# Attention operands: one merged key stack, a shift row inside the max scores, fewer and wider q/k part DMAs, and a re-timed side-work schedule

A Trainium2 kernel in raw Bass, reviewed for correctness before it was run.

## The reference

~~~python
import numpy as np
import jax
import jax.numpy as jnp
def _softmax(x, axis=-1):
    return jax.nn.softmax(x, axis=axis)
def _gelu(x):
    return jax.nn.gelu(x, approximate=True)
def _silu(x):
    return jax.nn.silu(x)
def _sigmoid(x):
    return jax.nn.sigmoid(x)
def _layernorm(x, axis=-1, eps=1e-05):
    m = jnp.mean(x, axis=axis, keepdims=True)
    v = jnp.var(x, axis=axis, keepdims=True)
    return (x - m) / jnp.sqrt(v + eps)
def _scatter_add(tgt, idx, src, axis=0):
    return tgt.at[idx].add(src)
def _segment_sum(src, seg, n):
    return jax.ops.segment_sum(src, seg, n)
kernel_name = 'mk_macaron_d1_jaxref_r8_fc5962'
def setup_inputs(seed: int=0):
    np.random.seed(seed)
    _w = jnp.asarray
    def _L0_attn_setup():
        import jax, jax.numpy as jnp
        import numpy as np
        B, S, D, H = (2, 256, 128, 16)
        HD = D // H
        MAX_BIAS = 8.0
        def _alibi_bias(T, Sk, dtype):
            slopes = (2.0 ** (-MAX_BIAS / H)) ** jnp.arange(1, H + 1, dtype=dtype)
            qpos = jnp.arange(T)[:, None]
            kpos = jnp.arange(Sk)[None, :]
            rel = -jnp.abs(kpos - qpos).astype(dtype)
            return slopes[:, None, None] * rel[None]
        key = jax.random.key(seed)
        ks = jax.random.split(key, 5)
        sc = 1.0 / np.sqrt(D)
        return {'x': jax.random.normal(ks[0], (B, S, D), jnp.float32), 'Wq': jax.random.normal(ks[1], (D, D), jnp.float32) * sc, 'bq': jnp.zeros((D,), jnp.float32), 'Wk': jax.random.normal(ks[2], (D, D), jnp.float32) * sc, 'bk': jnp.zeros((D,), jnp.float32), 'Wv': jax.random.normal(ks[3], (D, D), jnp.float32) * sc, 'bv': jnp.zeros((D,), jnp.float32), 'Wo': jax.random.normal(ks[4], (D, D), jnp.float32) * sc, 'bo': jnp.zeros((D,), jnp.float32)}
    _L0_attn_in = _L0_attn_setup()
    def _L0_ffn_setup():
        import jax, jax.numpy as jnp
        import numpy as np
        B, T, D, E, TOP_K = (4, 512, 128, 8, 2)
        CAPACITY_FACTOR = 1.5
        key = jax.random.key(seed)
        k1, k2, k3 = jax.random.split(key, 3)
        x = jax.random.normal(k1, (B, T, D), dtype=jnp.float32)
        Wr = jax.random.normal(k2, (E, D), dtype=jnp.float32) * 0.02
        We = jax.random.normal(k3, (E, D, D), dtype=jnp.float32) * 0.02
        return {'x': x, 'Wr': Wr, 'We': We}
    _L0_ffn_in = _L0_ffn_setup()
    _d = {'L0_attn_x': _L0_attn_in['x'], 'L0_attn_Wq': _L0_attn_in['Wq'], 'L0_attn_bq': _L0_attn_in['bq'], 'L0_attn_Wk': _L0_attn_in['Wk'], 'L0_attn_bk': _L0_attn_in['bk'], 'L0_attn_Wv': _L0_attn_in['Wv'], 'L0_attn_bv': _L0_attn_in['bv'], 'L0_attn_Wo': _L0_attn_in['Wo'], 'L0_attn_bo': _L0_attn_in['bo'], 'L0_ffn_Wr': _L0_ffn_in['Wr'], 'L0_ffn_We': _L0_ffn_in['We']}
    _x0 = _d['L0_attn_x']
    _d['L0_attn_x'] = jax.random.normal(jax.random.fold_in(jax.random.key(seed), 1), (16, 512, 128), dtype=_x0.dtype)
    del _x0
    return _d
def reference(L0_attn_x, L0_attn_Wq, L0_attn_bq, L0_attn_Wk, L0_attn_bk, L0_attn_Wv, L0_attn_bv, L0_attn_Wo, L0_attn_bo, L0_ffn_Wr, L0_ffn_We):
    def _L0_attn_ref(x, Wq, bq, Wk, bk, Wv, bv, Wo, bo):
        import jax, jax.numpy as jnp
        import numpy as np
        B, S, D, H = (2, 256, 128, 16)
        HD = D // H
        MAX_BIAS = 8.0
        def _alibi_bias(T, Sk, dtype):
            slopes = (2.0 ** (-MAX_BIAS / H)) ** jnp.arange(1, H + 1, dtype=dtype)
            qpos = jnp.arange(T)[:, None]
            kpos = jnp.arange(Sk)[None, :]
            rel = -jnp.abs(kpos - qpos).astype(dtype)
            return slopes[:, None, None] * rel[None]
        Bb, Ss, Dd = x.shape
        q = (x @ Wq + bq).reshape(Bb, Ss, H, HD)
        k = (x @ Wk + bk).reshape(Bb, Ss, H, HD)
        v = (x @ Wv + bv).reshape(Bb, Ss, H, HD)
        scores = jnp.einsum('bthd,bshd->bhts', q, k) / jnp.sqrt(jnp.asarray(HD, x.dtype))
        alibi = _alibi_bias(Ss, Ss, x.dtype)
        causal = jnp.triu(jnp.ones((Ss, Ss), bool), 1)
        scores = scores + alibi[None]
        scores = jnp.where(causal[None, None], -jnp.inf, scores)
        attn = jax.nn.softmax(scores, axis=-1)
        out = jnp.einsum('bhts,bshd->bthd', attn, v).reshape(Bb, Ss, Dd)
        return out @ Wo + bo
    def _L0_ffn_ref(x, Wr, We):
        import jax, jax.numpy as jnp
        import numpy as np
        B, T, D, E, TOP_K = (4, 512, 128, 8, 2)
        CAPACITY_FACTOR = 1.5
        Bb, Tt, Dd = x.shape
        Ee = Wr.shape[0]
        K = TOP_K
        C = int(Tt * K / Ee * CAPACITY_FACTOR) + 1
        logits = jnp.einsum('btd,ed->bte', x, Wr)
        top_vals, top_idx = jax.lax.top_k(logits, K)
        w = jax.nn.softmax(top_vals, axis=-1)
        flat_e = top_idx.reshape(Bb, Tt * K)
        oh = jax.nn.one_hot(flat_e, Ee, dtype=jnp.int32)
        pos_all = jnp.cumsum(oh, axis=1) - oh
        pos = jnp.take_along_axis(pos_all, flat_e[..., None], axis=-1)[..., 0]
        keep = pos < C
        b_idx = jnp.arange(Bb, dtype=jnp.int32)[:, None]
        dst = (b_idx * Ee + flat_e) * C + pos
        dst = jnp.where(keep, dst, Bb * Ee * C).reshape(-1)
        x_rep = jnp.repeat(x, K, axis=1).reshape(-1, Dd)
        buf = jnp.zeros((Bb * Ee * C, Dd), dtype=x.dtype).at[dst].add(x_rep, mode='drop')
        expert_in = buf.reshape(Bb, Ee, C, Dd)
        expert_out = jnp.einsum('becd,edf->becf', expert_in, We)
        gathered = jnp.take(expert_out.reshape(Bb * Ee * C, Dd), dst, axis=0, mode='fill', fill_value=0.0)
        gathered = gathered.reshape(Bb, Tt, K, Dd)
        out = jnp.einsum('btk,btkd->btd', w, gathered)
        return out
    x = L0_attn_x
    x = x + 0.5 * _L0_ffn_ref(_layernorm(x, axis=-1), L0_ffn_Wr, L0_ffn_We)
    x = x + _L0_attn_ref(_layernorm(x, axis=-1), L0_attn_Wq, L0_attn_bq, L0_attn_Wk, L0_attn_bk, L0_attn_Wv, L0_attn_bv, L0_attn_Wo, L0_attn_bo)
    x = x + 0.5 * _L0_ffn_ref(_layernorm(x, axis=-1), L0_ffn_Wr, L0_ffn_We)
    return x
_drawn_inputs = setup_inputs
def setup_inputs(seed=0):
    import zlib
    import numpy as np
    out = dict(_drawn_inputs(seed))
    spreads = {'L0_attn_bq': (0.0, 0.333),
     'L0_attn_bk': (0.0, 0.8),
     'L0_attn_bv': (0.0, 0.1),
     'L0_attn_bo': (0.0, 0.1)}
    factors = {}
    for name, (base, spread) in spreads.items():
        noise = np.random.default_rng([zlib.crc32(name.encode()), seed]).standard_normal(out[name].shape)
        drawn = base * np.exp(spread * noise) if base else spread * noise
        out[name] = jnp.asarray(drawn.astype(out[name].dtype))
    for name, factor in factors.items():
        out[name] = (out[name] * factor).astype(out[name].dtype)
    return out
~~~

## The kernel before

This version passed the check below.

Parts that the change does not touch are left out, as marked.

~~~python
from contextlib import ExitStack
import numpy as np
import concourse.bass as bass
from concourse import mybir
F32 = mybir.dt.float32
U32 = mybir.dt.uint32
BF16 = mybir.dt.bfloat16
ALU = mybir.AluOpType
ACT = mybir.ActivationFunctionType
AX = mybir.AxisListType
P = 128
NSEQ, S, D = 16, 512, 128
T = S // P
H, HD = 16, 8
E, TOP_K = 8, 2
CAP = int(S * TOP_K / E * 1.5) + 1
EPS = 1e-5
DMA = 16
Q_PARTS = [0, 0, 0, 1, 1, 2]
K_PARTS = [0, 1, 2, 0, 1, 0]
HEAD_ROWS = len(Q_PARTS) * HD
ALIBI_ROW = HEAD_ROWS
FINE_ROW = ALIBI_ROW + 3
FINE = 12
FINES = -(-P // FINE)
FAR_ROW = FINE_ROW + FINES
SHIFT_ROW = FAR_ROW + 1
SIDE = 64
assert SHIFT_ROW + 1 == SIDE
PAIRS = H // 2
GROUPS = H // 4
VW = 32
VS = 16
def bf16_parts(a, n):
    parts, rest = [], np.asarray(a, np.float64)
# ... lines 36 to 43 left out
class Consts:
    def __init__(self, nc, ctx):
# ... lines 46 to 53 left out
        self.placed = ctx.enter_context(nc.semaphore("consts_placed"))
        self.N_PLACED = 2 * DMA
        def place(name, data, dtype):
            src = nc.inline_tensor(np.ascontiguousarray(data), name + "_const")
            dst = ctx.enter_context(nc.sbuf_tensor(name, list(data.shape), dtype))
# ... lines 59 to 71 left out
        group, within = at // FINE, at % FINE
        fine = np.arange(FINES)[:, None]
        k_fine = np.where(group == fine, -(2.0 ** (10 * within)), 0.0)
        q_fine = np.where(group == fine, 2.0 ** (4 - 10 * within), np.where(group < fine, 2.0 ** 14, 0.0))
        k_far = -(2.0 ** np.round(0.43 * (np.arange(S) - S // 2) - 15))
        q_far = 2.0 ** np.round(-0.43 * (np.arange(S) - S // 2) - 15)
        self.k_max_rows, self.k_exp_rows = [], []
        for ab in range(2):
            rows = np.zeros((SIDE - ALIBI_ROW, PAIRS, S), np.uint16)
            rows[0:3] = bf16_parts(slopes[ab::2, None] * np.arange(S)[None, :], 3)
            rows[SHIFT_ROW - ALIBI_ROW] = one
            rows[FAR_ROW - ALIBI_ROW] = bf16_parts(k_far, 1)[0]
            self.k_exp_rows.append(nc.inline_tensor(rows, f"k_exp_rows_{ab}").ap().bitcast(BF16))
            rows = rows[:FAR_ROW - ALIBI_ROW].copy()
            rows[3:] = bf16_parts(k_fine, 1)[0][:, None]
            self.k_max_rows.append(nc.inline_tensor(rows, f"k_max_rows_{ab}").ap().bitcast(BF16))
        rows = np.full((SHIFT_ROW - ALIBI_ROW, PAIRS, S), one, np.uint16)
        rows[FINE_ROW - ALIBI_ROW:FAR_ROW - ALIBI_ROW] = bf16_parts(q_fine, 1)[0][:, None]
        rows[FAR_ROW - ALIBI_ROW] = bf16_parts(q_far, 1)[0]
        self.q_rows = nc.inline_tensor(rows, "q_rows").ap().bitcast(BF16)
def moe_layer(nc, tag, x, consts, Wr, We, x_in=None, out=None, ahead=None):
    with ExitStack() as ctx:
        def sb(name, shape, dt=F32):
            return ctx.enter_context(nc.sbuf_tensor(f"{tag}_{name}", shape, dt))
        def ps(name, shape):
            return ctx.enter_context(nc.psum_tensor(f"{tag}_{name}", shape, F32))
        def sem(name):
            return ctx.enter_context(nc.semaphore(f"{tag}_{name}"))
# ... lines 100 to 108 left out
        L = sb("L", [P, T, E])
# ... lines 110 to 122 left out
        HE = E // 2
# ... lines 124 to 144 left out
        RT, GAP, PICKED = 12, 4, 7
# ... lines 146 to 163 left out
        def halves_summed(b, t):
            n = b * T + t
            return 1 if isinstance(n, int) and n == 0 else n * 3
        def all_steps(eng, step):
            step(-1, 1, 0, False, True, True)
            step(0, 0, 1, True, True, True)
# ... lines 170 to 175 left out
        @block.sync
        def _(sp):
            if x_in is not None:
                src = x_in.rearrange("b (t p) d -> p (b t) d", p=P)
                def load(b, u):
                    sp.dma_start(sequence(b), src[:, bass.ds(b * T, T), :]).then_inc(x_loaded[u], DMA)
                load(0, 0)
                for dst, c in consts.loads:
                    sp.dma_start(dst[:], c).then_inc(consts.placed, DMA)
                load(1, 1)
            sp.dma_start(we[:], We.rearrange("e d f -> d e f")).then_inc(w_in, DMA)
            with nc.allow_non_contiguous_dma(reason="the router's 1024 weights, once"):
                sp.dma_start(wrT[:], Wr.rearrange("e d -> d e")).then_inc(w_in, DMA)
            if x_in is not None:
                with sp.Fori(1, NSEQ // 2) as i:
                    for u in range(2):
                        sp.wait_ge(x_loaded[u], i * DMA)
                        load(2 * i + u, u)
            if ahead:
# ... lines 195 to 338 left out
        def _(dve):
# ... lines 340 to 347 left out
            def aggregate(b):
# ... lines 349 to 352 left out
                ins.then_inc(stats_done, 1)
            def add_eps(b):
                dve.wait_ge(stats_done, b + 1)
                if after(b, 0):
                    dve.wait_ge(rstd_done, b)
                nc.vector.tensor_scalar(veps[:], mean_var[:, :, 1], EPS, 0.0, ALU.add, ALU.add).then_inc(eps_added, 1)
            def shift_mean(b):
                dve.wait_ge(rstd_done, b + 1)
                nc.vector.scalar_tensor_tensor(out=nmr[:], in0=mean_var[:, :, 0], scalar=-1.0, in1=rstd[:],
# ... lines 362 to 365 left out
            def route(b, par, n):
# ... lines 367 to 393 left out
                elif n == 5:
                    dve.wait_ge(egap_done, b + 1)
                    nc.vector.tensor_scalar(den[:], egap[:], 1.0, 2.0, ALU.add, ALU.mult).then_inc(route_step, 1)
                    nc.vector.tensor_tensor(g2[:], second[:], over_e(egap[:].unsqueeze(2)), ALU.mult).then_inc(
                        route_step, 1)
                elif n == 6:
# ... lines 400 to 402 left out
                elif n == 7:
                    dve.wait_ge(route_step, done + 10)
                    nc.vector.tensor_tensor(gw[:], g12[:], over_e(w1[:].unsqueeze(2)), ALU.mult).then_inc(
                        route_step, 1)
                elif n == 8:
# ... lines 408 to 420 left out
            ROUTE_AFTER = {(1, 0): [0], (1, 1): [1], (1, 2): [2], (1, 3): [3], (2, 0): [4], (2, 2): [5],
                           (2, 3): [6], (3, 0): [7], (3, 3): [8]}
            def step(b, par, half, this, next1, next2):
                if next2:
                    statistics(b + 2, par, half)
                for t in range(T):
                    if this:
                        dve.wait_ge(lo_out, b * T + t + 1)
                        if t == 0:
                            dve.wait_ge(route_step, b * RT + RT)
                            dve.wait_ge(hn_done, b + 1)
                    for k in range(HE):
                        if this and k % 2 == 0:
# ... lines 434 to 445 left out
                        if next2 and (t, k) == (1, 0):
                            shift_mean(b + 2)
            dve.wait_ge(consts.placed, consts.N_PLACED)
            statistics(0, 0, 0)
            aggregate(0)
            add_eps(0)
            shift_mean(0)
            all_steps(dve, step)
            for e in (2, 3):
                add_expert(NSEQ - 1, 1, T - 1, e)
SIDE_WORK = [
    {3: "turn_h", 7: "project_q"},
    {0: "project_k", 5: "shift_hi", 9: "turn_o1"},
    {3: "turn_o", 7: "shift_lo"},
    {0: "project_v", 4: "output", 9: "turn_o0"},
]
PREPARE = {(0, 10): "split_q0", (1, 0): "split_q1", (1, 1): "split_q2", (1, 2): "split_q3",
           (1, 3): "split_k0", (1, 4): "split_k1", (1, 5): "split_k2", (1, 6): "split_k3", (2, 4): "add_bias",
           (3, 0): "statistics", (3, 1): "aggregate", (3, 2): "add_eps", (3, 3): "take_root", (3, 6): "shift_mean",
           (3, 7): "normalise0", (3, 8): "normalise1", (3, 9): "normalise2", (3, 10): "normalise3"}
PV_AFTER = {3: 0, 5: 1, 7: 2, 9: 3}
MAX_UNITS = 11
EXP_UNITS = 10
MASK_UNITS = 4
def max_unit(n):
    return [(3, [0]), (3, [1]), (3, [2]), (3, [3]), (2, [0]), (2, [1]), (2, [2]), (2, [3]),
# ... lines 472 to 478 left out
class AttentionOperands:
    def __init__(self, nc, ctx, consts, Wq, bq, Wk, bk, Wv, bv, Wo, bo):
        def sb(name, shape, dt=F32):
            return ctx.enter_context(nc.sbuf_tensor(f"att_{name}", shape, dt))
        self.nc, self.consts = nc, consts
        self.w = {n: sb(n, [P, D]) for n in ("wq", "wk", "wv", "wo")}
        self.weights = list(zip(self.w.values(), (Wq, Wk, Wv, Wo)))
        self.bq_col, self.bk_col = sb("bq_col", [P, 1]), sb("bk_col", [P, 1])
        self.bv_col, self.bo_rows = sb("bv_col", [P, 1]), sb("bo_rows", [P, D])
        self.biases = (bq, bk, bv, bo)
        self.q_st = [sb(f"q_st{i}", [P, PAIRS, S], BF16) for i in range(2)]
        self.k_max = [sb(f"k_max{i}", [P, PAIRS, S], BF16) for i in range(2)]
        self.k_exp = [sb(f"k_exp{i}", [P, PAIRS, S], BF16) for i in range(2)]
        self.v = [sb(f"v{i}", [P, T, PAIRS, 2, VW]) for i in range(2)]
        self.weights_in = ctx.enter_context(nc.semaphore("att_weights_in"))
        self.rows_in = ctx.enter_context(nc.semaphore("att_rows_in"))
        self.v_set = ctx.enter_context(nc.semaphore("att_v_set"))
        self.N_WEIGHTS, self.N_ROWS, self.N_V = 8 * DMA, 12 * DMA, 6
    def load(self, eng):
        for dst, src in self.weights:
            eng.dma_start(dst[:], src).then_inc(self.weights_in, DMA)
        bq, bk, bv, bo = self.biases
        eng.dma_start(self.bq_col[:], bq.rearrange("(p a) -> p a", a=1)).then_inc(self.weights_in, DMA)
        eng.dma_start(self.bk_col[:], bk.rearrange("(p a) -> p a", a=1)).then_inc(self.weights_in, DMA)
        eng.dma_start(self.bv_col[:], bv.rearrange("(p a) -> p a", a=1)).then_inc(self.weights_in, DMA)
        eng.dma_start(self.bo_rows[:], bo.partition_broadcast(P)).then_inc(self.weights_in, DMA)
        for i in range(2):
            for ab in range(2):
                r = ab * SIDE
                eng.dma_start(self.q_st[i][r + ALIBI_ROW:r + SHIFT_ROW], self.consts.q_rows).then_inc(self.rows_in, DMA)
                eng.dma_start(self.k_max[i][r + ALIBI_ROW:r + FAR_ROW],
                              self.consts.k_max_rows[ab]).then_inc(self.rows_in, DMA)
                eng.dma_start(self.k_exp[i][r + ALIBI_ROW:r + SIDE],
                              self.consts.k_exp_rows[ab]).then_inc(self.rows_in, DMA)
    def set_v(self, pool):
        for i in range(2):
            self.nc.gpsimd.memset(self.v[i][:], 0.0).then_inc(self.v_set, 1)
        pool.wait_ge(self.v_set, 2)
        for i in range(2):
            for ab in range(2):
                one = ab * VS + HD
                self.nc.gpsimd.memset(self.v[i][:, :, :, ab, one:one + 1], 1.0).then_inc(self.v_set, 1)
def attention(nc, x, consts, ops):
    scratch = nc.dram_tensor("qk_parts", [2, 2, len(Q_PARTS), 2, HD, PAIRS, S], BF16, kind="Internal").ap()
    w, q_st, k_max, k_exp, v = ops.w, ops.q_st, ops.k_max, ops.k_exp, ops.v
    bq_col, bk_col, bv_col, bo_rows = ops.bq_col, ops.bk_col, ops.bv_col, ops.bo_rows
    with ExitStack() as ctx:
        def sb(name, shape, dt=F32):
            return ctx.enter_context(nc.sbuf_tensor(f"att_{name}", shape, dt))
        def ps(name, shape):
            return ctx.enter_context(nc.psum_tensor(f"att_{name}", shape, F32))
        def sem(name):
            return ctx.enter_context(nc.semaphore(f"att_{name}"))
# ... lines 532 to 551 left out
        RING = 3
# ... lines 553 to 562 left out
        hn_done = sem("hn_done")
        bias_added = sem("bias_added")
        split_step = both(lambda s: sem(f"split_step{s}"))
        scratch_in = both(lambda i: both(lambda s: sem(f"scratch_in{i}{s}")))
        stack_in = both(lambda i: both(lambda hf: sem(f"stack_in{i}{hf}")))
        shift_in = both(lambda i: both(lambda hf: sem(f"shift_in{i}{hf}")))
        SCRATCH_DMAS = len(Q_PARTS)
        STACK_DMAS = 6
        SHIFT_DMAS = 2
        max_out = sem("max_out")
        max_read = sem("max_read")
        exp_out = sem("exp_out")
        exp_done = sem("exp_done")
        masked = sem("masked")
        pv_out = sem("pv_out")
# ... lines 578 to 581 left out
        NM, NE, NK = GROUPS * MAX_UNITS, GROUPS * EXP_UNITS, GROUPS * MASK_UNITS
        HALVES = GROUPS // 2
        order = [what for g in SIDE_WORK for what in g.values()]
        def present(b, what):
            if not isinstance(b, int):
                return True
            offset = {"turn_h": 2, "project_q": 2, "project_k": 2, "project_v": 1, "shift_lo": 1, "shift_hi": 0,
                      "turn_o1": -1, "turn_o": -1, "output": -1, "turn_o0": 0}[what]
            return 0 <= b + offset < NSEQ
        L = len(order)
        before = {-2: 0}
        for n in range(-1, 3):
            before[n] = before[n - 1] + sum(present(n - 1, what) for what in order)
        before[NSEQ - 2] = before[2] + (NSEQ - 4) * L
        for n in range(NSEQ - 1, NSEQ + 2):
            before[n] = before[n - 1] + sum(present(n - 1, what) for what in order)
        def use(b, what):
            here = order[:order.index(what) + 1]
            if isinstance(b, int) and b in before:
                return before[b] + sum(present(b, w) for w in here)
            return b * L + (before[2] - 2 * L + len(here))
        block = ctx.enter_context(nc.Block())
        def xt(b, t):
            return x[:, bass.ds((b * T + t) * D, D)]
        def sequence(b):
            return x[:, bass.ds(b * (T * D), T * D)].rearrange("p (t d) -> p t d", d=D)
        def all_steps(eng, step):
            for b in range(-3, 2):
                step(b, b % 2, b // 2)
# ... lines 611 to 613 left out
            for b in range(NSEQ - 4, NSEQ + 1):
                step(b, b % 2, b // 2)
        def there(b):
            return not isinstance(b, int) or 0 <= b < NSEQ
        def walk(b, par, half, on_max=None, on_exp=None, on_pv=None, on_side=None, on_prepare=None):
            for g in range(GROUPS):
                for n in range(MAX_UNITS):
                    if on_max and there(b + 1):
                        on_max(b + 1, 1 - par, half + par, g, n)
                    if on_exp and n < EXP_UNITS and there(b):
                        on_exp(b, par, half, g, n)
                    if on_prepare and (g, n) in PREPARE:
                        if g < GROUPS - 1 and there(b + 2):
                            on_prepare(b + 2, par, half + 1, PREPARE[g, n])
                        if g == GROUPS - 1 and there(b + 3):
                            on_prepare(b + 3, 1 - par, half + par + 1, PREPARE[g, n])
                    if on_side and n in SIDE_WORK[g] and present(b, SIDE_WORK[g][n]):
                        on_side(b, par, half, SIDE_WORK[g][n])
                    if on_pv and n in PV_AFTER:
                        if g > 0 and there(b):
                            on_pv(b, par, g - 1, PV_AFTER[n])
                        if g == 0 and there(b - 1):
                            on_pv(b - 1, 1 - par, GROUPS - 1, PV_AFTER[n])
        def dve_splits(b, which):
            return isinstance(b, int) and b == 0 and which == "k"
        def split(eng, ops_of, passed, b, par, half, what):
            s, n = int(what[-2] == "k"), int(what[-1])
            if n == 0:
                eng.wait_ge(side_read, use(b - 2, "project_k" if s else "project_q"))
                if after(b, 0):
                    eng.wait_ge(scratch_in[1 - par][s], (half + par) * (SCRATCH_DMAS * DMA))
                eng.sem_inc(passed, 1)
                ins = ops_of.tensor_scalar(parts[s][:, 0], qk[s][:], 1.0, 1.0, ALU.mult, ALU.mult)
            elif n == 1:
                eng.wait_ge(split_step[s], b * 4 + 1)
                ins = ops_of.tensor_tensor(rest[s][:], qk[s][:], parts[s][:, 0], ALU.subtract)
            elif n == 2:
                eng.wait_ge(split_step[s], b * 4 + 2)
                eng.sem_inc(passed, 1)
                ins = ops_of.tensor_scalar(parts[s][:, 1], rest[s][:], 1.0, 1.0, ALU.mult, ALU.mult)
            else:
                eng.wait_ge(split_step[s], b * 4 + 3)
                ins = ops_of.tensor_tensor(parts[s][:, 2], rest[s][:], parts[s][:, 1], ALU.subtract)
            ins.then_inc(split_step[s], 1)
        @block.sync
        def _(sp):
            def store_parts(b, par, half, side):
                which = (Q_PARTS, K_PARTS)[side]
                for term in sorted(range(len(which)), key=lambda t: which[t]):
                    part = which[term]
                    sp.wait_ge(split_step[side], b * 4 + (1, 3, 4)[part])
                    sp.dma_start(scratch[par, side, term].rearrange("u d r s -> r (u d) s"),
                                 parts[side][:, part]).then_inc(scratch_in[par][side], DMA)
            def stack(b, par, half, hf):
                if hf == 0:
                    for side in range(2):
                        sp.wait_ge(scratch_in[par][side], half * (SCRATCH_DMAS * DMA) + SCRATCH_DMAS * DMA)
                if after(b, 1):
                    sp.wait_ge(exp_out, (b - 2) * NE + (hf + 1) * NE // 2)
                pairs = slice(hf * PAIRS // 2, (hf + 1) * PAIRS // 2)
                for side, stacks in ((0, (q_st,)), (1, (k_max, k_exp))):
                    for dst in stacks:
                        for ab in range(2):
                            sp.dma_start(dst[par][ab * SIDE:ab * SIDE + HEAD_ROWS, pairs, :],
                                         scratch[par, side, :, ab, :, pairs]).then_inc(
                                stack_in[par][hf], DMA)
            def place_shift(b, par, half, hf):
                sp.wait_ge(side_read, use(b if hf else b - 1, "shift_hi" if hf else "shift_lo"))
                pairs = slice(hf * PAIRS // 2, (hf + 1) * PAIRS // 2)
                for ab in range(2):
                    rows = PAIRS // 2 * T
                    sp.dma_start(q_st[par][ab * SIDE + SHIFT_ROW:ab * SIDE + SHIFT_ROW + 1, pairs, :],
                                 shift[ab * rows:(ab + 1) * rows, :]).then_inc(shift_in[par][hf], DMA)
            def step(b, par, half):
                if there(b):
                    place_shift(b, par, half, 1)
                if there(b + 2):
                    store_parts(b + 2, par, half + 1, 0)
                    store_parts(b + 2, par, half + 1, 1)
# ... lines 693 to 699 left out
        def _(pe):
            def take_max_scores(b, par, half, g, n):
                i, heads = max_unit(n)
                m = g * MAX_UNITS + n
                if n == 0 and g in (0, 2):
                    pe.wait_ge(stack_in[par][g // 2], half * (STACK_DMAS * DMA) + STACK_DMAS * DMA)
                if m >= RING:
                    pe.wait_ge(max_read, b * NM + (m - RING + 1))
# ... lines 708 to 710 left out
                width = (i + 1) * P
                half_at, ab = g // 2, 1 - g % 2
                for c, hh in enumerate(heads):
                    r, at, low = 4 * half_at + hh, c * width, ab * SIDE
                    if i > 0:
                        nc.tensor.matmul(max_ps[m % RING][:, at:at + width - P],
                                         q_st[par][low:low + FINE_ROW, r, i * P:(i + 1) * P],
                                         k_max[par][low:low + FINE_ROW, r, 0:width - P], start=True, stop=True)
                    mm = nc.tensor.matmul(max_ps[m % RING][:, at + width - P:at + width],
                                          q_st[par][low:low + FAR_ROW, r, i * P:(i + 1) * P],
                                          k_max[par][low:low + FAR_ROW, r, width - P:width], start=True, stop=True)
                mm.then_inc(max_out, 1)
            def take_exp_scores(b, par, half, g, n):
                m = g * EXP_UNITS + n
                if n == 0 and g in (0, 2):
                    pe.wait_ge(shift_in[par][g // 2], half * (SHIFT_DMAS * DMA) + SHIFT_DMAS * DMA)
                if m >= RING:
                    pe.wait_ge(exp_done, b * NE + (m - RING + 1))
                elif after(b, 0):
                    last = max(k for k in range(NE) if k % RING == m % RING)
                    pe.wait_ge(exp_done, (b - 1) * NE + (last + 1))
                low = (g % 2) * SIDE
                for hh, j, c in exp_unit(n):
                    r = 4 * (g // 2) + hh
                    mm = nc.tensor.matmul(exp_ps[m % RING][:, c:c + S - j * P],
                                          k_exp[par][low:low + SIDE, r, j * P:(j + 1) * P],
                                          q_st[par][low:low + SIDE, r, j * P:S], start=True, stop=True)
                mm.then_inc(exp_out, 1)
            def weigh_values(b, par, g, j):
                half_at, ab = divmod(g, 2)
                if j == 0:
                    pe.wait_ge(masked, b * NK + (g + 1) * MASK_UNITS)
                    if ab == 0 and (g > 0 or after(b, 0)):
                        pe.wait_ge(pv_read, b * HALVES + half_at)
                    if g == 0:
                        pe.wait_ge(side_read, use(b - 1, "project_v"))
                for hh in range(4):
                    n, c = next((n, c) for n in range(EXP_UNITS) for h, jj, c in exp_unit(n) if (h, jj) == (hh, j))
# ... lines 749 to 752 left out
                    mm.then_inc(pv_out, 1)
            def side(b, par, half, what):
                n = use(b, what)
                if not isinstance(n, int) or n > 1:
                    pe.wait_ge(side_read, n - 1)
                if what == "turn_h":
                    pe.wait_ge(hn_done, (b + 2) * T + T)
                    for t in range(T):
                        mm = nc.tensor.transpose(side_ps[:, t * P:(t + 1) * P], hn[:, t, :], consts.ident)
                elif what in ("project_q", "project_k"):
                    mm = nc.tensor.matmul(side_ps[:], w["wq" if what == "project_q" else "wk"][:], hT[par][:],
                                          start=True, stop=True)
                elif what == "project_v":
# ... lines 766 to 773 left out
                elif what == "turn_o":
                    pe.wait_ge(side_read, use(b, "turn_o1"))
                    for t in range(T):
                        mm = nc.tensor.transpose(side_ps[:, t * P:(t + 1) * P], o[:, t, :], consts.ident)
# ... lines 778 to 781 left out
                else:
                    hf = int(what[-1])
                    pe.wait_ge(pv_read, (b - 1 if hf else b) * HALVES + (hf + 1))
                    for t in range(T):
                        mm = nc.tensor.transpose(side_ps[:, t * P:(t + 1) * P], oT[:, t * P:(t + 1) * P], consts.ident)
                mm.then_inc(turned, 1)
            def step(b, par, half):
                walk(b, par, half, take_max_scores, take_exp_scores, weigh_values, side)
            pe.wait_ge(ops.weights_in, ops.N_WEIGHTS)
            pe.wait_ge(ops.rows_in, ops.N_ROWS)
            pe.wait_ge(ops.v_set, ops.N_V)
            pe.wait_ge(bv_spread, 1)
            nc.tensor.matmul(side_ps[:, 0:D], bv_cols[:], w["wo"][:], start=True, stop=True).then_inc(bias_out, 1)
            pe.wait_ge(bias_ready, 1)
            all_steps(pe, step)
        @block.scalar
        def _(act):
            def exponentiate(b, par, half, g, n):
                m = g * EXP_UNITS + n
                act.wait_ge(exp_out, b * NE + (m + 1))
                if n == 0:
                    if g >= 2:
                        act.wait_ge(pv_out, b * GROUPS + (g - 1))
                    elif after(b, 0):
                        act.wait_ge(pv_out, (b - 1) * GROUPS + (g + 3))
                nc.scalar.activation(probs[g % 2][:, n, :], exp_ps[m % RING][:], ACT.Exp).then_inc(exp_done, 1)
            def copy_values(b, par, g, j):
                if j < T - 1 or g % 2 == 0:
                    return
                hf = g // 2
                act.wait_ge(pv_out, b * GROUPS + (g + 1))
                if hf == 1:
                    act.wait_ge(turned, use(b, "turn_o0"))
                elif after(b, 0):
                    act.wait_ge(turned, use(b, "turn_o1"))
                nc.scalar.activation(oT[:], pv_ps[:], ACT.Copy).then_inc(pv_read, 1)
            def side(b, par, half, what):
                if what in ("project_v", "output", "turn_o0", "turn_o1"):
                    return
                act.wait_ge(turned, use(b, what))
                if what == "turn_h":
                    nc.scalar.activation(hT[par][:], side_ps[:], ACT.Copy).then_inc(side_read, 1)
                elif what in ("project_q", "project_k"):
                    s = int(what == "project_k")
                    if after(b, -2):
                        act.wait_ge(split_step[s], (b + 1) * 4 + 4)
                    nc.scalar.activation(qk[s][:], side_ps[:], ACT.Identity,
                                         bias=(bk_col if s else bq_scaled)[:],
                                         scale=1.0 if s else HD ** -0.5).then_inc(side_read, 1)
                elif what in ("shift_lo", "shift_hi"):
                    hi = what == "shift_hi"
                    if hi:
                        act.wait_ge(shift_in[par][0], (half + 1) * (SHIFT_DMAS * DMA))
                    elif after(b, -1):
                        act.wait_ge(shift_in[par][1], (half + 1) * (SHIFT_DMAS * DMA))
                    nc.scalar.activation(shift[:], side_ps[0:T * H // 2, 0:P // 2].bitcast(BF16),
                                         ACT.Copy).then_inc(side_read, 1)
                elif what == "turn_o":
                    nc.scalar.activation(o_fm[:], side_ps[:], ACT.Copy).then_inc(side_read, 1)
            def normalise(b, par, half, what):
                if what[:-1] != "normalise":
                    return
                t = int(what[-1])
                if t == 0:
                    act.wait_ge(nmr_done, b + 1)
                    if after(b, 0):
                        act.wait_ge(turned, use(b - 3, "turn_h"))
                nc.scalar.activation(hn[:, t, :], xt(b, t), ACT.Identity,
                                     bias=nmr[:, t:t + 1], scale=rstd[:, t:t + 1]).then_inc(hn_done, 1)
            def step(b, par, half):
                walk(b, par, half, None, exponentiate, copy_values, side, normalise)
            act.wait_ge(ops.weights_in, ops.N_WEIGHTS)
            nc.scalar.activation(bq_scaled[:], bq_col[:], ACT.Copy, scale=HD ** -0.5).then_inc(bias_scaled, 1)
            act.wait_ge(bias_scaled, 1)
            all_steps(act, step)
        @block.gpsimd
        def _(pool):
# ... lines 859 to 871 left out
            def prepare(b, par, half, what):
# ... lines 873 to 875 left out
                elif what == "take_root":
                    pool.wait_ge(eps_added, b + 1)
                    if after(b, 0):
                        pool.wait_ge(hn_done, b * T)
                    nc.gpsimd.tensor_tensor(rstd[:], veps[:], consts.half_neg, ALU.pow).then_inc(rstd_done, 1)
                elif what == "add_bias":
                    pool.wait_ge(hn_done, b * T + T)
                    seq = sequence(b)
                    if not after(b, 0):
# ... lines 885 to 887 left out
            def step(b, par, half):
                walk(b, par, half, on_exp=mask, on_prepare=prepare)
            pool.wait_ge(ops.weights_in, ops.N_WEIGHTS)
            all_steps(pool, step)
        @block.vector
        def _(dve):
            def find_max(b, par, half, g, n):
# ... lines 895 to 898 left out
                nc.vector.tensor_reduce(neg_max[par][:, g // 2, 1 - g % 2, heads[0]:heads[0] + len(heads), i],
                                        max_ps[m % RING][:, 0:len(heads) * width].rearrange("p (r k) -> p r k", k=width),
                                        AX.X, ALU.max, negate=True).then_inc(max_read, 1)
            def statistics(b, par, half, what):
                if what[:-2] == "split_" and dve_splits(b, what[-2]):
                    split(dve, nc.vector, dve_passed, b, par, half, what)
# ... lines 905 to 921 left out
                elif what == "shift_mean":
                    dve.wait_ge(rstd_done, b + 1)
                    nc.vector.scalar_tensor_tensor(out=nmr[:], in0=mean_var[:, :, 0], scalar=-1.0, in1=rstd[:],
                                                   op0=ALU.mult, op1=ALU.mult).then_inc(nmr_done, 1)
            def side(b, par, half, what):
                if what == "project_v":
                    dve.wait_ge(turned, use(b, what))
                    if after(b, 0):
                        dve.wait_ge(pv_out, b * GROUPS)
                    nc.vector.tensor_copy(
                        v[1 - par][:].rearrange("p t r s c -> p t r (s c)").rearrange(
                            "p t r (k c) -> p t r k c", c=VS)[:, :, :, 0:4:3, 0:HD],
                        side_ps[:].rearrange("p (t r s c) -> p t r s c", t=T, s=2, c=HD)).then_inc(side_read, 1)
                elif what == "output":
                    dve.wait_ge(turned, use(b, what))
                    dve.wait_ge(bias_added, b)
                    seq = sequence(b - 1)
                    nc.vector.tensor_tensor(seq, side_ps[:].rearrange("p (t d) -> p t d", d=D), seq,
                                            ALU.add).then_inc(side_read, 1)
                elif what in ("turn_o0", "turn_o1"):
                    hf = int(what[-1])
                    c = b - 1 if hf else b
                    dve.wait_ge(turned, use(b, what))
                    heads = side_ps[:].rearrange("p (t h c) -> p t h c", t=T, c=VS)
                    nc.vector.reciprocal(rden[:].unsqueeze(3), heads[:, :, :, HD:HD + 1]).then_inc(rden_done, 1)
                    dve.wait_ge(rden_done, c * HALVES + (hf + 1))
                    nc.vector.tensor_tensor(o[:, :, hf * PAIRS * HD:(hf + 1) * PAIRS * HD].rearrange("p t (h c) -> p t h c", c=HD),
                                            heads[:, :, :, 0:HD], rden[:].unsqueeze(3).to_broadcast([P, T, PAIRS, HD]),
                                            ALU.mult).then_inc(side_read, 1)
            def step(b, par, half):
                walk(b, par, half, find_max, None, None, side, statistics)
            dve.wait_ge(ops.weights_in, ops.N_WEIGHTS)
            dve.wait_ge(ops.v_set, ops.N_V)
            nc.vector.tensor_copy(bv_cols[:], bv_col[:].to_broadcast([P, P])).then_inc(bv_spread, 1)
            dve.wait_ge(bias_out, 1)
            nc.vector.tensor_tensor(out_bias[:], side_ps[:, 0:D], bo_rows[:], ALU.add).then_inc(bias_ready, 1)
            all_steps(dve, step)
def macaron(nc, x_in, Wq, bq, Wk, bk, Wv, bv, Wo, bo, Wr, We, out):
    with ExitStack() as ctx:
        x = ctx.enter_context(nc.sbuf_tensor("x", [P, NSEQ * T * D], F32))
# ... lines 962 to 966 left out
_INS = ["L0_attn_x", "L0_attn_Wq", "L0_attn_bq", "L0_attn_Wk", "L0_attn_bk", "L0_attn_Wv", "L0_attn_bv",
        "L0_attn_Wo", "L0_attn_bo", "L0_ffn_Wr", "L0_ffn_We"]
def kernel(**inputs):
    import concourse.bacc as bacc
    from concourse.bass_utils import run_bass_kernel_spmd
    arrays = {f"in_{n}": np.ascontiguousarray(inputs[n]) for n in _INS}
    nc = bacc.Bacc("TRN2", target_bir_lowering=False, num_devices=1)
    args = [nc.dram_tensor(n, list(a.shape), mybir.dt.from_np(a.dtype), kind="ExternalInput").ap()
            for n, a in arrays.items()]
    args.append(nc.dram_tensor("out", [NSEQ, S, D], F32, kind="ExternalOutput").ap())
    macaron(nc, *args)
    r = run_bass_kernel_spmd(nc, [arrays], core_ids=[0])
    return r.results[0]["out"]
~~~

## The change

The change drops the separate `k_max` and `k_exp` stacks and keeps one `k_st`. Its rows are ordered so that off-diagonal max scores use the first `FAR_ROW` rows, exp scores the first `FINE_ROW`, and the diagonal max block all 64. The shift row of `q_st` is zeroed with each new stack so that it adds nothing to the max.
Wq, bq, Wk and bk are permuted on the host so that each bf16 part goes to scratch in one 128-partition broadcast DMA, and the two shift DMAs become one. `turn_h` moves one step earlier and the other side work is re-spaced to shorten the chain from projection to stack.

~~~diff
--- before.py
+++ after.py
@@ -16,18 +16,19 @@
 CAP = int(S * TOP_K / E * 1.5) + 1
 EPS = 1e-5
 DMA = 16
 Q_PARTS = [0, 0, 0, 1, 1, 2]
-K_PARTS = [0, 1, 2, 0, 1, 0]
+K_PARTS = [1, 0, 2, 0, 1, 0]
+PART_TERMS = [[slice(0, 3), slice(3, 5), slice(5, 6)], [slice(1, 6, 2), slice(0, 5, 4), slice(2, 3)]]
 HEAD_ROWS = len(Q_PARTS) * HD
 ALIBI_ROW = HEAD_ROWS
-FINE_ROW = ALIBI_ROW + 3
+FAR_ROW = ALIBI_ROW + 3
+SHIFT_ROW = FAR_ROW + 1
+FINE_ROW = SHIFT_ROW + 1
 FINE = 12
 FINES = -(-P // FINE)
-FAR_ROW = FINE_ROW + FINES
-SHIFT_ROW = FAR_ROW + 1
 SIDE = 64
-assert SHIFT_ROW + 1 == SIDE
+assert FINE_ROW + FINES == SIDE
 PAIRS = H // 2
 GROUPS = H // 4
 VW = 32
 VS = 16
@@ -74,22 +75,23 @@
         k_fine = np.where(group == fine, -(2.0 ** (10 * within)), 0.0)
         q_fine = np.where(group == fine, 2.0 ** (4 - 10 * within), np.where(group < fine, 2.0 ** 14, 0.0))
         k_far = -(2.0 ** np.round(0.43 * (np.arange(S) - S // 2) - 15))
         q_far = 2.0 ** np.round(-0.43 * (np.arange(S) - S // 2) - 15)
-        self.k_max_rows, self.k_exp_rows = [], []
+        fine_at, far_at = FINE_ROW - ALIBI_ROW, FAR_ROW - ALIBI_ROW
+        self.k_rows = []
         for ab in range(2):
             rows = np.zeros((SIDE - ALIBI_ROW, PAIRS, S), np.uint16)
             rows[0:3] = bf16_parts(slopes[ab::2, None] * np.arange(S)[None, :], 3)
+            rows[far_at] = bf16_parts(k_far, 1)[0]
             rows[SHIFT_ROW - ALIBI_ROW] = one
-            rows[FAR_ROW - ALIBI_ROW] = bf16_parts(k_far, 1)[0]
-            self.k_exp_rows.append(nc.inline_tensor(rows, f"k_exp_rows_{ab}").ap().bitcast(BF16))
-            rows = rows[:FAR_ROW - ALIBI_ROW].copy()
-            rows[3:] = bf16_parts(k_fine, 1)[0][:, None]
-            self.k_max_rows.append(nc.inline_tensor(rows, f"k_max_rows_{ab}").ap().bitcast(BF16))
-        rows = np.full((SHIFT_ROW - ALIBI_ROW, PAIRS, S), one, np.uint16)
-        rows[FINE_ROW - ALIBI_ROW:FAR_ROW - ALIBI_ROW] = bf16_parts(q_fine, 1)[0][:, None]
-        rows[FAR_ROW - ALIBI_ROW] = bf16_parts(q_far, 1)[0]
+            rows[fine_at:] = bf16_parts(k_fine, 1)[0][:, None]
+            self.k_rows.append(nc.inline_tensor(rows, f"k_rows_{ab}").ap().bitcast(BF16))
+        rows = np.full((SIDE - ALIBI_ROW, PAIRS, S), one, np.uint16)
+        rows[far_at] = bf16_parts(q_far, 1)[0]
+        rows[SHIFT_ROW - ALIBI_ROW] = 0
+        rows[fine_at:] = bf16_parts(q_fine, 1)[0][:, None]
         self.q_rows = nc.inline_tensor(rows, "q_rows").ap().bitcast(BF16)
+        self.no_shift = nc.inline_tensor(np.zeros((2, PAIRS // 2, S), np.uint16), "no_shift").ap().bitcast(BF16)
 def moe_layer(nc, tag, x, consts, Wr, We, x_in=None, out=None, ahead=None):
     with ExitStack() as ctx:
         def sb(name, shape, dt=F32):
             return ctx.enter_context(nc.sbuf_tensor(f"{tag}_{name}", shape, dt))
@@ -453,17 +455,17 @@
             all_steps(dve, step)
             for e in (2, 3):
                 add_expert(NSEQ - 1, 1, T - 1, e)
 SIDE_WORK = [
-    {3: "turn_h", 7: "project_q"},
-    {0: "project_k", 5: "shift_hi", 9: "turn_o1"},
-    {3: "turn_o", 7: "shift_lo"},
-    {0: "project_v", 4: "output", 9: "turn_o0"},
+    {2: "project_q", 4: "shift_hi", 8: "project_k"},
+    {1: "turn_o1", 6: "project_v"},
+    {1: "turn_o", 6: "shift_lo", 10: "output"},
+    {1: "turn_o0", 8: "turn_h"},
 ]
-PREPARE = {(0, 10): "split_q0", (1, 0): "split_q1", (1, 1): "split_q2", (1, 2): "split_q3",
-           (1, 3): "split_k0", (1, 4): "split_k1", (1, 5): "split_k2", (1, 6): "split_k3", (2, 4): "add_bias",
-           (3, 0): "statistics", (3, 1): "aggregate", (3, 2): "add_eps", (3, 3): "take_root", (3, 6): "shift_mean",
-           (3, 7): "normalise0", (3, 8): "normalise1", (3, 9): "normalise2", (3, 10): "normalise3"}
+PREPARE = {(0, 5): "split_q0", (0, 6): "split_q1", (0, 7): "split_q2", (0, 8): "split_q3",
+           (0, 10): "split_k0", (1, 0): "split_k1", (1, 1): "split_k2", (1, 2): "split_k3", (2, 5): "add_bias"}
+NORMALISE = {(2, 0): "statistics", (2, 1): "aggregate", (2, 2): "add_eps", (2, 3): "take_root", (2, 7): "shift_mean",
+             (2, 8): "normalise0", (2, 9): "normalise1", (2, 10): "normalise2", (3, 0): "normalise3"}
 PV_AFTER = {3: 0, 5: 1, 7: 2, 9: 3}
 MAX_UNITS = 11
 EXP_UNITS = 10
 MASK_UNITS = 4
@@ -486,15 +488,14 @@
         self.bq_col, self.bk_col = sb("bq_col", [P, 1]), sb("bk_col", [P, 1])
         self.bv_col, self.bo_rows = sb("bv_col", [P, 1]), sb("bo_rows", [P, D])
         self.biases = (bq, bk, bv, bo)
         self.q_st = [sb(f"q_st{i}", [P, PAIRS, S], BF16) for i in range(2)]
-        self.k_max = [sb(f"k_max{i}", [P, PAIRS, S], BF16) for i in range(2)]
-        self.k_exp = [sb(f"k_exp{i}", [P, PAIRS, S], BF16) for i in range(2)]
+        self.k_st = [sb(f"k_st{i}", [P, PAIRS, S], BF16) for i in range(2)]
         self.v = [sb(f"v{i}", [P, T, PAIRS, 2, VW]) for i in range(2)]
         self.weights_in = ctx.enter_context(nc.semaphore("att_weights_in"))
         self.rows_in = ctx.enter_context(nc.semaphore("att_rows_in"))
         self.v_set = ctx.enter_context(nc.semaphore("att_v_set"))
-        self.N_WEIGHTS, self.N_ROWS, self.N_V = 8 * DMA, 12 * DMA, 6
+        self.N_WEIGHTS, self.N_ROWS, self.N_V = 8 * DMA, 8 * DMA, 6
     def load(self, eng):
         for dst, src in self.weights:
             eng.dma_start(dst[:], src).then_inc(self.weights_in, DMA)
         bq, bk, bv, bo = self.biases
@@ -504,13 +505,10 @@
         eng.dma_start(self.bo_rows[:], bo.partition_broadcast(P)).then_inc(self.weights_in, DMA)
         for i in range(2):
             for ab in range(2):
                 r = ab * SIDE
-                eng.dma_start(self.q_st[i][r + ALIBI_ROW:r + SHIFT_ROW], self.consts.q_rows).then_inc(self.rows_in, DMA)
-                eng.dma_start(self.k_max[i][r + ALIBI_ROW:r + FAR_ROW],
-                              self.consts.k_max_rows[ab]).then_inc(self.rows_in, DMA)
-                eng.dma_start(self.k_exp[i][r + ALIBI_ROW:r + SIDE],
-                              self.consts.k_exp_rows[ab]).then_inc(self.rows_in, DMA)
+                eng.dma_start(self.q_st[i][r + ALIBI_ROW:r + SIDE], self.consts.q_rows).then_inc(self.rows_in, DMA)
+                eng.dma_start(self.k_st[i][r + ALIBI_ROW:r + SIDE], self.consts.k_rows[ab]).then_inc(self.rows_in, DMA)
     def set_v(self, pool):
         for i in range(2):
             self.nc.gpsimd.memset(self.v[i][:], 0.0).then_inc(self.v_set, 1)
         pool.wait_ge(self.v_set, 2)
@@ -519,9 +517,9 @@
                 one = ab * VS + HD
                 self.nc.gpsimd.memset(self.v[i][:, :, :, ab, one:one + 1], 1.0).then_inc(self.v_set, 1)
 def attention(nc, x, consts, ops):
     scratch = nc.dram_tensor("qk_parts", [2, 2, len(Q_PARTS), 2, HD, PAIRS, S], BF16, kind="Internal").ap()
-    w, q_st, k_max, k_exp, v = ops.w, ops.q_st, ops.k_max, ops.k_exp, ops.v
+    w, q_st, k_st, v = ops.w, ops.q_st, ops.k_st, ops.v
     bq_col, bk_col, bv_col, bo_rows = ops.bq_col, ops.bk_col, ops.bv_col, ops.bo_rows
     with ExitStack() as ctx:
         def sb(name, shape, dt=F32):
             return ctx.enter_context(nc.sbuf_tensor(f"att_{name}", shape, dt))
@@ -565,11 +563,11 @@
         split_step = both(lambda s: sem(f"split_step{s}"))
         scratch_in = both(lambda i: both(lambda s: sem(f"scratch_in{i}{s}")))
         stack_in = both(lambda i: both(lambda hf: sem(f"stack_in{i}{hf}")))
         shift_in = both(lambda i: both(lambda hf: sem(f"shift_in{i}{hf}")))
-        SCRATCH_DMAS = len(Q_PARTS)
-        STACK_DMAS = 6
-        SHIFT_DMAS = 2
+        SCRATCH_DMAS = 3
+        STACK_DMAS = 5
+        SHIFT_DMAS = 1
         max_out = sem("max_out")
         max_read = sem("max_read")
         exp_out = sem("exp_out")
         exp_done = sem("exp_done")
@@ -584,21 +582,18 @@
         order = [what for g in SIDE_WORK for what in g.values()]
         def present(b, what):
             if not isinstance(b, int):
                 return True
-            offset = {"turn_h": 2, "project_q": 2, "project_k": 2, "project_v": 1, "shift_lo": 1, "shift_hi": 0,
+            offset = {"turn_h": 3, "project_q": 2, "project_k": 2, "project_v": 1, "shift_lo": 1, "shift_hi": 0,
                       "turn_o1": -1, "turn_o": -1, "output": -1, "turn_o0": 0}[what]
             return 0 <= b + offset < NSEQ
         L = len(order)
-        before = {-2: 0}
-        for n in range(-1, 3):
-            before[n] = before[n - 1] + sum(present(n - 1, what) for what in order)
-        before[NSEQ - 2] = before[2] + (NSEQ - 4) * L
-        for n in range(NSEQ - 1, NSEQ + 2):
+        before = {-3: 0}
+        for n in range(-2, NSEQ + 2):
             before[n] = before[n - 1] + sum(present(n - 1, what) for what in order)
         def use(b, what):
             here = order[:order.index(what) + 1]
-            if isinstance(b, int) and b in before:
+            if isinstance(b, int):
                 return before[b] + sum(present(b, w) for w in here)
             return b * L + (before[2] - 2 * L + len(here))
         block = ctx.enter_context(nc.Block())
         def xt(b, t):
@@ -621,13 +616,12 @@
                     if on_max and there(b + 1):
                         on_max(b + 1, 1 - par, half + par, g, n)
                     if on_exp and n < EXP_UNITS and there(b):
                         on_exp(b, par, half, g, n)
-                    if on_prepare and (g, n) in PREPARE:
-                        if g < GROUPS - 1 and there(b + 2):
-                            on_prepare(b + 2, par, half + 1, PREPARE[g, n])
-                        if g == GROUPS - 1 and there(b + 3):
-                            on_prepare(b + 3, 1 - par, half + par + 1, PREPARE[g, n])
+                    if on_prepare and (g, n) in PREPARE and there(b + 2):
+                        on_prepare(b + 2, par, half + 1, PREPARE[g, n])
+                    if on_prepare and (g, n) in NORMALISE and there(b + 3):
+                        on_prepare(b + 3, 1 - par, half + par + 1, NORMALISE[g, n])
                     if on_side and n in SIDE_WORK[g] and present(b, SIDE_WORK[g][n]):
                         on_side(b, par, half, SIDE_WORK[g][n])
                     if on_pv and n in PV_AFTER:
                         if g > 0 and there(b):
@@ -657,34 +651,30 @@
             ins.then_inc(split_step[s], 1)
         @block.sync
         def _(sp):
             def store_parts(b, par, half, side):
-                which = (Q_PARTS, K_PARTS)[side]
-                for term in sorted(range(len(which)), key=lambda t: which[t]):
-                    part = which[term]
+                for part, terms in enumerate(PART_TERMS[side]):
                     sp.wait_ge(split_step[side], b * 4 + (1, 3, 4)[part])
-                    sp.dma_start(scratch[par, side, term].rearrange("u d r s -> r (u d) s"),
-                                 parts[side][:, part]).then_inc(scratch_in[par][side], DMA)
+                    dst = scratch[par, side, terms].rearrange("t u d r s -> (u d r) t s")
+                    sp.dma_start(dst, parts[side][:, part].unsqueeze(1).to_broadcast(list(dst.shape))).then_inc(
+                        scratch_in[par][side], DMA)
             def stack(b, par, half, hf):
-                if hf == 0:
-                    for side in range(2):
-                        sp.wait_ge(scratch_in[par][side], half * (SCRATCH_DMAS * DMA) + SCRATCH_DMAS * DMA)
+                pairs = slice(hf * PAIRS // 2, (hf + 1) * PAIRS // 2)
                 if after(b, 1):
                     sp.wait_ge(exp_out, (b - 2) * NE + (hf + 1) * NE // 2)
-                pairs = slice(hf * PAIRS // 2, (hf + 1) * PAIRS // 2)
-                for side, stacks in ((0, (q_st,)), (1, (k_max, k_exp))):
-                    for dst in stacks:
-                        for ab in range(2):
-                            sp.dma_start(dst[par][ab * SIDE:ab * SIDE + HEAD_ROWS, pairs, :],
-                                         scratch[par, side, :, ab, :, pairs]).then_inc(
-                                stack_in[par][hf], DMA)
+                sp.dma_start(q_st[par][SHIFT_ROW:SHIFT_ROW + SIDE + 1:SIDE, pairs, :],
+                             consts.no_shift).then_inc(stack_in[par][hf], DMA)
+                for side, dst in enumerate((q_st[par], k_st[par])):
+                    if hf == 0:
+                        sp.wait_ge(scratch_in[par][side], half * (SCRATCH_DMAS * DMA) + SCRATCH_DMAS * DMA)
+                    for ab in range(2):
+                        sp.dma_start(dst[ab * SIDE:ab * SIDE + HEAD_ROWS, pairs, :],
+                                     scratch[par, side, :, ab, :, pairs]).then_inc(stack_in[par][hf], DMA)
             def place_shift(b, par, half, hf):
                 sp.wait_ge(side_read, use(b if hf else b - 1, "shift_hi" if hf else "shift_lo"))
                 pairs = slice(hf * PAIRS // 2, (hf + 1) * PAIRS // 2)
-                for ab in range(2):
-                    rows = PAIRS // 2 * T
-                    sp.dma_start(q_st[par][ab * SIDE + SHIFT_ROW:ab * SIDE + SHIFT_ROW + 1, pairs, :],
-                                 shift[ab * rows:(ab + 1) * rows, :]).then_inc(shift_in[par][hf], DMA)
+                sp.dma_start(q_st[par][SHIFT_ROW:SHIFT_ROW + SIDE + 1:SIDE, pairs, :],
+                             shift[:]).then_inc(shift_in[par][hf], DMA)
             def step(b, par, half):
                 if there(b):
                     place_shift(b, par, half, 1)
                 if there(b + 2):
@@ -713,13 +703,13 @@
                 for c, hh in enumerate(heads):
                     r, at, low = 4 * half_at + hh, c * width, ab * SIDE
                     if i > 0:
                         nc.tensor.matmul(max_ps[m % RING][:, at:at + width - P],
-                                         q_st[par][low:low + FINE_ROW, r, i * P:(i + 1) * P],
-                                         k_max[par][low:low + FINE_ROW, r, 0:width - P], start=True, stop=True)
+                                         q_st[par][low:low + FAR_ROW, r, i * P:(i + 1) * P],
+                                         k_st[par][low:low + FAR_ROW, r, 0:width - P], start=True, stop=True)
                     mm = nc.tensor.matmul(max_ps[m % RING][:, at + width - P:at + width],
-                                          q_st[par][low:low + FAR_ROW, r, i * P:(i + 1) * P],
-                                          k_max[par][low:low + FAR_ROW, r, width - P:width], start=True, stop=True)
+                                          q_st[par][low:low + SIDE, r, i * P:(i + 1) * P],
+                                          k_st[par][low:low + SIDE, r, width - P:width], start=True, stop=True)
                 mm.then_inc(max_out, 1)
             def take_exp_scores(b, par, half, g, n):
                 m = g * EXP_UNITS + n
                 if n == 0 and g in (0, 2):
@@ -732,10 +722,10 @@
                 low = (g % 2) * SIDE
                 for hh, j, c in exp_unit(n):
                     r = 4 * (g // 2) + hh
                     mm = nc.tensor.matmul(exp_ps[m % RING][:, c:c + S - j * P],
-                                          k_exp[par][low:low + SIDE, r, j * P:(j + 1) * P],
-                                          q_st[par][low:low + SIDE, r, j * P:S], start=True, stop=True)
+                                          k_st[par][low:low + FINE_ROW, r, j * P:(j + 1) * P],
+                                          q_st[par][low:low + FINE_ROW, r, j * P:S], start=True, stop=True)
                 mm.then_inc(exp_out, 1)
             def weigh_values(b, par, g, j):
                 half_at, ab = divmod(g, 2)
                 if j == 0:
@@ -755,9 +745,9 @@
                 n = use(b, what)
                 if not isinstance(n, int) or n > 1:
                     pe.wait_ge(side_read, n - 1)
                 if what == "turn_h":
-                    pe.wait_ge(hn_done, (b + 2) * T + T)
+                    pe.wait_ge(hn_done, (b + 3) * T + T)
                     for t in range(T):
                         mm = nc.tensor.transpose(side_ps[:, t * P:(t + 1) * P], hn[:, t, :], consts.ident)
                 elif what in ("project_q", "project_k"):
                     mm = nc.tensor.matmul(side_ps[:], w["wq" if what == "project_q" else "wk"][:], hT[par][:],
@@ -819,9 +809,9 @@
                 if what in ("project_v", "output", "turn_o0", "turn_o1"):
                     return
                 act.wait_ge(turned, use(b, what))
                 if what == "turn_h":
-                    nc.scalar.activation(hT[par][:], side_ps[:], ACT.Copy).then_inc(side_read, 1)
+                    nc.scalar.activation(hT[1 - par][:], side_ps[:], ACT.Copy).then_inc(side_read, 1)
                 elif what in ("project_q", "project_k"):
                     s = int(what == "project_k")
                     if after(b, -2):
                         act.wait_ge(split_step[s], (b + 1) * 4 + 4)
@@ -844,9 +834,9 @@
                 t = int(what[-1])
                 if t == 0:
                     act.wait_ge(nmr_done, b + 1)
                     if after(b, 0):
-                        act.wait_ge(turned, use(b - 3, "turn_h"))
+                        act.wait_ge(turned, use(b - 4, "turn_h"))
                 nc.scalar.activation(hn[:, t, :], xt(b, t), ACT.Identity,
                                      bias=nmr[:, t:t + 1], scale=rstd[:, t:t + 1]).then_inc(hn_done, 1)
             def step(b, par, half):
                 walk(b, par, half, None, exponentiate, copy_values, side, normalise)
@@ -969,8 +959,12 @@
 def kernel(**inputs):
     import concourse.bacc as bacc
     from concourse.bass_utils import run_bass_kernel_spmd
     arrays = {f"in_{n}": np.ascontiguousarray(inputs[n]) for n in _INS}
+    for n in ("Wq", "bq", "Wk", "bk"):
+        a = arrays[f"in_L0_attn_{n}"]
+        by_side = a.reshape(-1, PAIRS, 2, HD).transpose(0, 2, 3, 1)
+        arrays[f"in_L0_attn_{n}"] = np.ascontiguousarray(by_side).reshape(a.shape)
     nc = bacc.Bacc("TRN2", target_bir_lowering=False, num_devices=1)
     args = [nc.dram_tensor(n, list(a.shape), mybir.dt.from_np(a.dtype), kind="ExternalInput").ap()
             for n, a in arrays.items()]
     args.append(nc.dram_tensor("out", [NSEQ, S, D], F32, kind="ExternalOutput").ap())
~~~

## The check

The check is the build for the chip, then a run in the instruction-level simulator with its race detector on. The run must end, and the outputs must be finite and agree with the reference within bounds. The ways it can end:

A. it passes
B. a data race: two accesses to the same memory (SBUF, PSUM or DRAM) that nothing orders, a PSUM bank conflict among them
C. a semaphore race: a wait that different increments can meet, or an increment or clear that is not ordered with a wait and can change what the wait sees
D. deadlock or hang: instructions wait on each other for ever, whether the build finds the cycle, the simulator stops, or the run times out
E. NaN or inf turns up in an output or on the way
F. wrong values: finite, but they differ from the reference by more than the check allows
G. a read of memory that was never written or still holds another tile's data, or an access out of bounds
H. the build refuses the kernel: no space, an operand or instruction that the hardware rules do not allow, or a check of the builder such as low-precision accumulation
I. the chip stops the program with an error

## The review, before the run

**Shift row of `q_st` (least trusted).** It now has two lives: zero for the diagonal max, then the shift for exp.
- Zero before max: `no_shift` increments `stack_in`, and `STACK_DMAS = 5` is 1 + 2 + 2. PE waits for it at g = 0 and g = 2.
- Shift after max: max units of half 0 → `max_read` → shift transpose → ACT `side_read` → `place_shift`. Pairs 0–3 and 4–7 are separate, so max of groups 2 and 3 does not touch the row being filled.
- Zero after exp: `stack` waits `exp_out, (b - 2) * NE + (hf + 1) * NE // 2` before `no_shift`.
- `load` now also writes this row, and for b = 0 and 1 `stack` has no `exp_out` wait. The order is still there. `store_parts` precedes `stack` on SP and waits on `split_step`, which needs a projection, which PE issues only after `pe.wait_ge(ops.rows_in, ops.N_ROWS)`. `N_ROWS` is 2·2·2 = 8 DMAs.

**Row layout.** Rows are 48 head, 3 alibi, far 51, shift 52, fine 53–63, which make 64. The off-diagonal max takes 51 rows and exp takes 53, without fine. The diagonal max gains the far product. For s ≤ t it is about −2^-30 or smaller in size, and for masked s it is negative and finite (at most about 2^25). Every row is loaded, so nothing unwritten is read.

**Parts and scratch.** K_PARTS [1,0,2,0,1,0] against Q_PARTS still gives the pairs 01, 00, 02, 10, 11, 20. The slices (1,6,2), (0,5,4) and (2,3) match it. The host order (u,d,r) matches `(u d r) t s`, and both weights and biases are permuted. V and O keep their own order. `SCRATCH_DMAS = 3` equals the DMAs issued. Overwriting scratch for b+2 follows project_q of step b, by which time PE has waited on both halves of stack b.

**Shift DMA.** Destination [2,4,512] and source [32,128] both hold 4096 elements, in order (ab, pair, t, p). `SHIFT_DMAS = 1` agrees. Partition step 64 is in dim 0, and the Trainium skill's DMA page objects only to partition steps in later dims. The row sets (52,116) and (0–47, 64–111) are disjoint, unless a checker uses bounding boxes.

**Side-work counts.** Steps −3 to 1 have 1, 3, 5, 7 and 10 items, so `before[2]` = 26 and L = 10. The runtime formula gives 16 at b = 1, which equals `before[1]`. It stays linear through step 12 and covers the loop. `use(b - 4, "turn_h")` reaches −3 at the least, and that key exists.

**Buffers under the new timing.**
- `hT`: turn_h of step b writes `hT[1 - par]`. Its last reader, project_v of b+1, comes earlier in the same step (1,6).
- `hn`: normalise waits for turn_h of the previous sequence, and PE waits `(b + 3) * T + T`.
- `v[1 - par]`: project_v at (1,6) waits `pv_out, b * GROUPS`, whose last matmul is at (0,9).
- `oT`: copies are at (2,9) and (0,9), turn_o0 at (3,1) and turn_o1 at (1,1), so each wait looks backward.
- `parts` and `qk`: split_q0 (0,5) follows project_q (0,2), and split_k0 (0,10) follows project_k (0,8). The `scratch_in` and `split_step` waits cover the previous sequence.
- `shift`: shift_hi waits for placement of lo, and shift_lo for placement of hi.
- add_bias at (2,5) waits for a normalise of the step before.

**Deadlock.** Ordering every event by (step, g, n), each cross-engine wait points to an earlier position or to its producer at the same one. SP takes hi shift (0,4), q parts (0,5–8), k parts (0,10)–(1,2), then stacks. PREPARE and NORMALISE share no key.

**PSUM.** `side_ps` is still a strict chain of `turned` and `side_read`, and the other banks are unchanged.

What remains open is whether the builder and race tracker handle partition-strided and interleaved DMA patterns exactly.

A 74%, B 8%, C 2%, D 4%, E 1%, F 4%, G 1%, H 5%, I 1%

Forecast: A

## The result

The version passed the check. It also gave the right result on a Trainium2 chip.

## Why

The version passed the check and gave the right result on a chip. In those runs the design held. The slips named here were not run.

**The shift row.** It is zero for the max and a real shift for exp. The zero is ordered before the diagonal max because `no_shift` increments `stack_in`, and `STACK_DMAS = 5` counts it with two q and two k DMAs. The zero is ordered after the previous use by `sp.wait_ge(exp_out, (b - 2) * NE + (hf + 1) * NE // 2)`. `NE // 2` is 20, exactly the exp units of two groups, which use one half of the pairs. `place_shift` waits for `side_read` of the shift, and exp waits for `shift_in`, now one DMA per half. The step from `max_read` to the shift transpose lies partly in left-out lines.

**One key stack instead of two.** The old `stack` already waited on `exp_out` before writing both `k_max` and `k_exp`, so merging them needs no later wait. The rows keep the uses apart. Exp stops at `FINE_ROW` (53) and so never meets the fine rows. Off-diagonal max stops at `FAR_ROW` (51). Only the diagonal block takes all 64 rows. Exp over `SIDE` rows would have added the position-dependent fine terms to the scores: finite, wrong values.

In the diagonal max, the far product is about -2^-30 or smaller in size for s ≤ t. For masked keys it is finite, because s - t is at most 127.

**Parts and feature order.** The host permutes Wq, bq, Wk and bk to (u, d, r), and `"t u d r s -> (u d r) t s"` reads that order. `K_PARTS = [1, 0, 2, 0, 1, 0]` puts part 0 at 1, 3, 5, which is the slice (1, 6, 2). The old order put it at 0, 3, 5, which no regular slice covers. Paired with `Q_PARTS`, the six products are the same. Permuting the weights but not the biases would have added all but two of the 128 entries of each bias (0 and 127 keep their place) to a wrong feature.

**turn_h one step earlier.** Four places move together, besides the earlier `NORMALISE` slots and the count table's new first key:
- `present` uses offset 3.
- PE waits for `(b + 3) * T + T`.
- ACT writes `hT[1 - par]`.
- `normalise` waits for `use(b - 4, "turn_h")`.

With `b - 3` left in the last one, the run would have stopped. In step b-3, ACT reaches `normalise0` of sequence b at (2, 8), and PE reaches `turn_h` of that same sequence at (3, 8). ACT would wait for a transpose which itself waits for that normalise. With `hT[par]` left in, the next step's projections would have read another sequence, and the first ones a buffer that no `turn_h` had written.

**The counts.** Steps -3 to 1 hold 1, 3, 5, 7 and 10 side items, so `before[2]` is 26. The loop formula gives 16 at b = 1, which equals `before[1]`. Every item is present through step 12, so the linear form holds for the loop's look-back and look-ahead. The table now starts at -3, which `use(b - 4, "turn_h")` needs at b = 1.

**Row-strided DMAs.** `no_shift` writes rows 52 and 116 while the stack DMAs write rows 0–47 and 64–111, with nothing ordering them. The exact row sets are disjoint, and the race detector reported nothing.

**Not settled.** The rest of SP's `step`, the shift transposes and the definition of `at` are left out, so those links rest on the passing runs. No run isolates any one of these orderings.

## On a chip

A simulator pass alone leaves open how the chip completes the two-row DMAs: by the Trainium skill's page "DMA: Bandwidth & Descriptors", a HWDGE copy whose outermost dimension is 2 uses at most two engines and the sequencer posts the remaining increments (14 with two engines) at once, so a partial count would not tell which bytes have landed. The code waits for full totals, `STACK_DMAS * DMA` and `SHIFT_DMAS * DMA`, and the chip run shown gave the right result. Nothing shown says how that run's timing would vary over repeated runs.

## The review in hindsight

The forecast was right. The deciding step was to write out the side-work counts (1, 3, 5, 7, 10, `before[2]` = 26) and then order all waits by (step, g, n). That answered the deadlock and miscount cases for the re-timed schedule as far as the printed lines go. Working out the row ranges 51, 53 and 64 answered the value cases for the merged stack.

The review named the shift row as the least trusted place and ordered both of its lives by waits in the printed code, except one link. "max units of half 0 → `max_read` → shift transpose" is stated as fact although the code of that transpose is left out.

It listed `turn_h`'s buffer and the `b - 4` key but did not say that `b - 3` would have been a cycle, which is the sharpest reason that this wait had to move. Its one open doubt, partition-strided and interleaved DMA patterns, did no harm here: the builder took them, the race detector reported nothing and the values agreed. A pass does not show that the tracker handles such patterns exactly.

## What to carry to other kernels

When a stage moves to another step of a software pipeline, list every place that encodes its sequence number, such as presence offset, producer count, buffer parity and the wait that frees its input, and check that its producers still come before it in the step. Check that all of them moved by the same amount, because one left behind can make a stage wait for itself.
When two operand buffers are merged, check that the writer waits for the last reader of both, and that each reader's row range either excludes rows meant for the other or meets values there that do not change its result, as the diagonal max does with the zeroed shift row.
Recount each semaphore's DMAs per use, and wait for the full total, since by the Trainium skill's DMA page an intermediate count does not tell which bytes have landed.
